# A change to a kernel

A Trainium2 kernel in raw Bass. Each change is traced through the code before it is run; then its result is given, and at the end why.

## The inputs

From the reference program:

~~~python
kernel_name = 'mk_early_fusion_d1_tok_img1024_r4_8daf4b'
~~~

The reference program's inputs, by name, type and shape:

~~~text
x: float32 [32, 3, 96, 96]
txt: float32 [32, 32, 256]
L0_tok_ln1_g: float32 [768]
L0_tok_ln1_b: float32 [768]
L0_tok_W_proj: float32 [768, 256]
L0_tok_b_proj: float32 [256]
L0_tok_ln2_g: float32 [256]
L0_tok_ln2_b: float32 [256]
L0_tok_cls_token: float32 [1, 1, 256]
L0_tok_pos_emb: float32 [1, 37, 256]
L0_attn_q_w: float32 [16, 64, 256]
L0_attn_q_b: float32 [16, 1, 64]
L0_attn_k_w: float32 [16, 64, 256]
L0_attn_k_b: float32 [16, 1, 64]
L0_attn_v_w: float32 [16, 64, 256]
L0_attn_v_b: float32 [16, 1, 64]
L0_attn_l_w: float32 [256, 1024]
L0_attn_l_b: float32 [1, 256]
L0_ffn_w_g: float32 [256, 8]
L0_ffn_c_fc: float32 [8, 256, 1024]
L0_ffn_c_proj: float32 [8, 1024, 256]
~~~

## The kernel

This version passes the check below. Parts that the changes do not touch are left out, as marked.

~~~python
from contextlib import ExitStack
import concourse.bass as bass
from concourse import mybir
F32 = mybir.dt.float32
F32R = mybir.dt.float32r
BF16 = mybir.dt.bfloat16
I32 = mybir.dt.int32
U32 = mybir.dt.uint32
ALU = mybir.AluOpType
ACT = mybir.ActivationFunctionType
AX = mybir.AxisListType.X
BATCH, SEQ, D = 32, 69, 256
NPATCH, NTXT, PD = 36, 32, 768
HEADS, HD = 16, 64
NEXP, FF, TOPK = 8, 1024, 2
# ... lines 16 to 20 left out
KD = D // 128
KP = PD // 128
KF = FF // 128
PAIRS = HEADS // 2
# ... lines 25 to 29 left out
BPG = 4
GROUPS = BATCH // BPG
GT = BPG * SEQ
TPG = 3
TR = GT // TPG
# ... lines 35 to 38 left out
BANKS = 4
UH = HEADS // 2
UP = UH // 2
ROW = D + 1 + NEXP
XT = 6
XR = -(-CAP // (2 * XT)) * 2
SIZES = [min(XR, CAP - t * XR) for t in range(XT)]
HALVES = ((0, XT // 2 * XR), (XT // 2 * XR, CAP))
CHOICES = TOPK * NEXP
PARTS = 2
SPOTS = NEXP * PARTS * XT
# ... lines 50 to 79 left out
class Step:
    def __init__(self, i, k=None, span=1):
        self.i, self.k, self.span = i, k, span
    def of(self, f):
        if self.k is None:
            return f(self.i)
        return self.k * (f(self.i + self.span) - f(self.i)) + f(self.i)
def sweep(eng, body, n, head, tail, span):
# ... lines 88 to 93 left out
    for i in range(n - tail, n):
        body(Step(i))
def wait(eng, sem, step, f):
    assert step.k is None or f(step.i) >= 0
    if step.k is not None or f(step.i) > 0:
        eng.wait_ge(sem, step.of(f))
def wait_apart(eng, sem, step, f):
    wait(eng, sem, step, f)
    if step.k is not None:
# ... lines 103 to 112 stand in the diff
    return range(first[u], first[u + 1])
def group_uses(g, u):
    uses = []
# ... lines 116 to 126 stand in the diff
        uses += [("qkv", g + 1, c) for c in qkv_of(u)]
    return uses
def program(nc, patches, txt, ln1_g, ln1_b, w_proj, b_proj, ln2_g, ln2_b, cls, pos,
            w_qkv, b_qkv, w_l, b_l, w_g, c_fc, c_proj, ident_in, id_parts, out):
    USE = bank_uses()
    x2_dram = nc.dram_tensor("token_rows", (TOKENS, ROW), F32, kind="Internal").ap()
    ctx = ExitStack()
    with ctx:
        def sb(name, shape, dt=F32, stack=ctx):
            return stack.enter_context(nc.sbuf_tensor(name, shape, dt))
        def sem(name):
            return ctx.enter_context(nc.semaphore(name))
        pair = [ctx.enter_context(nc.psum_tensor(f"pair{i}", [128, 2, 512], F32)) for i in range(2)]
        shared = [ctx.enter_context(nc.psum_tensor(f"shared{i}", [128, 512], F32)) for i in range(2)] + [pair[1][:, i, :] for i in range(2)]
        vt_ps = ctx.enter_context(nc.psum_tensor("vt_ps", [128, 512], F32))
        ct_ps = ctx.enter_context(nc.psum_tensor("ct_ps", [128, 512], F32))
        ident = sb("ident", [128, 128])
        held = sb("held", [128, TILES * D])
        rows = held[0:TR, :].rearrange("p (t d) -> p t d", d=D)
# ... lines 146 to 159 left out
        sent = sb("sent", [TR, TPG, ROW])
# ... lines 161 to 166 left out
        gap = sb("gap", [TR, TPG])
# ... lines 168 to 173 left out
        rank = sb("rank", [TR, TPG, CHOICES])
# ... lines 175 to 183 left out
        table = sb("table", [XR, TOPK * NEXP, PARTS, XT])
# ... lines 185 to 188 left out
        bmem = ctx.enter_context(ExitStack())
        wq_hi = sb("wq_hi", [128, KD, NQKV * 128], F32R, bmem)
        wq_lo = sb("wq_lo", [128, KD, NQKV * 128], F32R, bmem)
        wl_hi = sb("wl_hi", [128, PAIRS, D], F32R, bmem)
        wl_lo = sb("wl_lo", [128, PAIRS, D], F32R, bmem)
        qkv = [sb(f"qkv{i}", [128, NQKV, GT], F32, bmem) for i in range(2)]
        ctx_hi = sb("ctx_hi", [128, PAIRS, GT], F32R, bmem)
        ctx_lo = sb("ctx_lo", [128, PAIRS, GT], F32R, bmem)
# ... lines 197 to 202 stand in the diff
        z_row = [sb(f"z_row{i}", [128, D], F32, bmem) for i in range(4)]
        g2_sb = sb("g2_sb", [128, D], F32, bmem)
        b2_sb = sb("b2_sb", [128, D], F32, bmem)
        bp_sb = sb("bp_sb", [2, D], F32, bmem)
# ... lines 207 to 222 left out
        at = PAIRS * D
# ... lines 224 to 229 left out
        with ExitStack() as smem:
            xT_hi = sb("xT_hi", [128, KD, GT], F32R, smem)
            xT_lo = sb("xT_lo", [128, KD, GT], F32R, smem)
            expo = [sb(f"expo{i}", [SEQ, UH, SEQ], F32, smem) for i in range(2)]
            vals = [sb(f"vals{i}", [SEQ, UH, HD], F32, smem) for i in range(2)]
# ... lines 235 to 242 stand in the diff
            n_mv = sb("n_mv", [TR, TPG, 2], F32, smem)
            n_rs = sb("n_rs", [TR, TPG], F32, smem)
            m_stat = sb("m_stat", [TR, TPG, 6], F32, smem)
            m_mv = sb("m_mv", [TR, TPG, 2], F32, smem)
            m_rs = sb("m_rs", [TR, TPG], F32, smem)
        bmem.close()
# ... lines 249 to 261 left out
        s_const, s_wp, s_gain, s_bp, s_small, s_wll, s_pos, s_ident, s_class, s_text = (
            sem(n) for n in ("s_const", "s_wp", "s_gain", "s_bp", "s_small", "s_wll", "s_pos", "s_ident", "s_class", "s_text"))
        s_wql = [sem(f"s_wql{i}") for i in range(6)]
        s_patch = [sem(f"s_patch{i}") for i in range(PBUF)]
        s_rows = [sem(f"s_rows{i}") for i in range(4)]
        s_zeros, s_half, s_masks, s_n_rs, s_m_rs = (
            sem(n) for n in ("s_zeros", "s_half", "s_masks", "s_n_rs", "s_m_rs"))
        s_a_ln, s_a_std, s_z_rs, s_turned, s_stat, s_pT, s_pT_hi, s_pT_lo, s_z, s_z1, s_z_ln, s_zmul, s_zrow = (
            sem(n) for n in ("s_a_ln", "s_a_std", "s_z_rs", "s_turned", "s_stat", "s_pT", "s_pT_hi", "s_pT_lo", "s_z", "s_z1", "s_z_ln",
                             "s_zmul", "s_zrow"))
        s_wp_hi, s_wp_lo, s_wq_hi, s_wq_lo, s_wq_lo2, s_wl_hi, s_wl_lo, s_gb, s_cs, s_sums = (
            sem(n) for n in ("s_wp_hi", "s_wp_lo", "s_wq_hi", "s_wq_lo", "s_wq_lo2", "s_wl_hi", "s_wl_lo", "s_gb", "s_cs", "s_sums"))
        s_full = [sem(f"s_full{i}") for i in range(BANKS)]
        s_free = [sem(f"s_free{i}") for i in range(BANKS)]
        s_h, s_n_ln, s_xn, s_xT_hi, s_xT_lo = (sem(n) for n in ("s_h", "s_n_ln", "s_xn", "s_xT_hi", "s_xT_lo"))
        s_vt, s_score, s_top, s_sub, s_exp, s_zs, s_zi, s_val, s_ctx, s_c_hi, s_c_lo = (
            sem(n) for n in ("s_vt", "s_score", "s_top", "s_sub", "s_exp", "s_zs", "s_zi", "s_val", "s_ctx", "s_c_hi", "s_c_lo"))
        s_h2, s_h2_out, s_m_ln, s_x2 = (sem(n) for n in ("s_h2", "s_h2_out", "s_m_ln", "s_x2"))
        s_pick, s_place, s_found, s_found_ix, s_chosen, s_rank, s_gap, s_egap, s_prob, s_ids, s_sent = (
            sem(n) for n in ("s_pick", "s_place", "s_found", "s_found_ix", "s_chosen", "s_rank", "s_gap", "s_egap",
# ... lines 282 to 287 stand in the diff
        s_xe, s_xe_hi, s_xe_lo, s_mid, s_gelu, s_act_hi, s_act_lo, s_y, s_yrow, s_added = (
            sem(n) for n in ("s_xe", "s_xe_hi", "s_xe_lo", "s_mid", "s_gelu", "s_act_hi", "s_act_lo", "s_y", "s_yrow", "s_added"))
        y_banks = [shared[0], shared[1], pair[0][:, 0, :], pair[0][:, 1, :], shared[0], shared[1]]
        def use(kind, step, shift, c):
            bank = USE[(kind, step.i + shift, c)][0]
            return bank, lambda i: USE[(kind, i + shift, c)][1]
# ... lines 294 to 298 left out
        def _(sp):
# ... lines 300 to 307 left out
            def move_rows(i):
                sp.wait_ge(s_zrow, i + 1)
                for n, m, t, r in PATCH_RUNS[i]:
                    sp.dma_start(rows[r:r + m, t, :], z_row[i % 4][n:n + m, :]).then_inc(s_rows[i % 4], 16)
            sp.dma_start(ident[:, :], ident_in).then_inc(s_ident, 16)
# ... lines 313 to 319 left out
            sp.dma_start(g2_sb[:, :], ln2_g.broadcast_to([128, D])).then_inc(s_small, 16)
            sp.dma_start(b2_sb[:, :], ln2_b.broadcast_to([128, D])).then_inc(s_small, 16)
# ... lines 322 to 344 left out
            sp.dma_start(wg_sb[:, :, :], w_g.rearrange("(k p) n -> p k n", p=128)).then_inc(s_const, 16)
# ... lines 346 to 351 left out
            def stage_b(st):
                g = st.of(lambda i: i)
                wait_apart(sp, s_h2, st, lambda i: i + 1)
                sp.dma_start(out_tile[:, bass.ds(g * TPG, TPG), :], h2[:, :, :]).then_inc(s_h2_out, 16)
# ... lines 356 to 361 left out
            sp.wait_ge(s_full[bank], n)
            sp.wait_ge(s_c_lo, UNITS * GROUPS)
            sp.wait_ge(s_free[0], USE[("logit", GROUPS - 1, 0)][1] - 1)
            load_fc(slice(0, 1))
            load_pj(slice(0, 1))
            def stage_d(st):
                if st.i + 1 < NEXP:
                    nxt = st.of(lambda i: i + 1)
# ... lines 370 to 372 left out
                    load_pj(bass.ds(nxt, 1))
            sweep(sp, stage_d, NEXP, 1, 1, 2)
            sp.wait_ge(s_h2_out, 16 * GROUPS)
            sp.wait_ge(s_added, 16 * XT * NEXP)
        @block.gpsimd
        def _(pool):
# ... lines 379 to 384 stand in the diff
            pool.memset(minus1[:, :], -1.0).then_inc(s_masks, 1)
            pool.wait_ge(s_masks, 3)
            pool.affine_select(out=tri[:, :], in_=tri[:, :], compare_op=ALU.is_gt, fill=0.0, base=0,
                               pattern=[[1, TR]], channel_multiplier=-1).then_inc(s_masks, 1)
# ... lines 389 to 400 left out
            pool.memset(table[:, :, :, :], 0.0).then_inc(s_masks, 1)
# ... lines 402 to 404 left out
            def root(rs, st, ready, f, done):
                wait(pool, ready, st, f)
                pool.tensor_tensor(rs, rs, half[0:rs.shape[0], 0:rs.shape[1]], ALU.pow).then_inc(done, 1)
            x2_tile = x2_dram.rearrange("(t p) d -> p t d", p=TR)
            def add_positions(st, shift):
                g = st.of(lambda i: i + shift)
                r = rows[:, g * TPG:(g + 1) * TPG, 0:D] if st.k is None else rows[:, bass.ds(g * TPG, TPG), 0:D]
                pool.tensor_tensor(r, r, pos_sb[:, :, :], ALU.add).then_inc(s_h, 1)
# ... lines 413 to 426 left out
            def rows_here(last):
                for p in range(4):
                    pool.wait_ge(s_rows[p], moved(p, last))
# ... lines 430 to 455 left out
            def root_mid(st, shift):
                if st.i + shift >= 1:
                    wait_apart(pool, s_sent, st, lambda i: 16 * (i + shift))
                root(m_rs[:, :], st, s_m_ln, lambda i: 3 * (i + shift + 1), s_m_rs)
                g = st.of(lambda i: i + shift)
                t = slice(g * TPG, (g + 1) * TPG) if st.k is None else bass.ds(g * TPG, TPG)
                pool.tensor_copy(sent[:, :, D:D + 1].bitcast(I32), ids[:, t, :]).then_inc(s_ids, 1)
            def weigh(st, shift):
                def before(n):
# ... lines 465 to 470 stand in the diff
                pool.tensor_tensor(prob[:, 0, :], denom[:, :], minus1[0:TR, :], ALU.pow).then_inc(s_prob, 1)
                before(2)
                pool.tensor_tensor(prob[:, 1, :], prob[:, 0, :], e_gap[:, :], ALU.mult).then_inc(s_prob, 1)
                before(3)
                for k in range(TOPK):
                    pool.tensor_tensor(part[:, k, :, :], chosen[:, :, k, :],
                                       prob[:, k, :].unsqueeze(2).broadcast_to([TR, TPG, NEXP]), ALU.mult).then_inc(s_prob, 1)
                before(5)
                pool.tensor_tensor(sent[:, :, D + 1:], part[:, 0, :, :], part[:, 1, :, :], ALU.add).then_inc(s_prob, 1)
            def store_x2(st, shift):
                wait(pool, s_prob, st, lambda i: 6 * (i + shift + 1))
                wait(pool, s_ids, st, lambda i: i + shift + 1)
                wait_apart(pool, s_x2, st, lambda i: i + shift + 1)
                g = st.of(lambda i: i + shift)
                pool.dma_start(x2_tile[:, bass.ds(g * TPG, TPG), :], sent[:, :, :]).then_inc(s_sent, 16)
            def spread(st, shift):
                def before(n):
                    wait(pool, s_spread, st, lambda i: SPREAD * (i + shift) + n)
                g = st.of(lambda i: i + shift)
                t = slice(g * TPG, (g + 1) * TPG) if st.k is None else bass.ds(g * TPG, TPG)
                wait(pool, s_reach, st, lambda i: i + shift + 1)
                pool.tensor_tensor(in_tile[:, :, :], reached[:, :, 0:XT], reached[:, :, 1:XT + 1], ALU.subtract)\
                    .then_inc(s_spread, 1)
                before(1)
                for n in range(PARTS):
                    pool.tensor_tensor(tile_id[:, :, n, :].rearrange("p (t k) s -> p t k s", k=TOPK),
                                       in_tile[:, :, :].rearrange("p (t k) s -> p t k s", k=TOPK),
                                       parts_of[:, t, n:n + 1].unsqueeze(3).broadcast_to([TR, TPG, TOPK, XT]), ALU.mult)\
                        .then_inc(s_spread, 1)
                before(3)
                if st.i + shift >= 1:
                    bank, nth = use("table", st, shift - 1, 0)
                    wait(pool, s_free[bank], st, nth)
                pool.tensor_tensor(in_spot[:, :, :, :],
                                   chosen[:, :, :, :].rearrange("p t k e -> p (t k) e").unsqueeze(3)
                                   .broadcast_to([TR, TPG * TOPK, NEXP, PARTS * XT]),
                                   tile_id[:, :, :, :].rearrange("p c n s -> p c (n s)").unsqueeze(2)
                                   .broadcast_to([TR, TPG * TOPK, NEXP, PARTS * XT]), ALU.mult).then_inc(s_spread, 1)
            def stage_b(st):
# ... lines 510 to 520 left out
                if st.i == GROUPS - 1:
                    pool.wait_ge(s_h2, GROUPS - 3)
                    for i in range(2):
                        pool.memset(xg[i][:, :, :], 0.0).then_inc(s_zeros, 1)
            rows_here(2)
            add_positions(Step(0), 1)
            root_in(Step(0), 1)
            rows_here(PT - 1)
# ... lines 529 to 536 stand in the diff
                wait(pool, s_blank, st, lambda i: i + shift + 1)
                wait_apart(pool, s_found_ix, st, lambda i: i + shift + 1)
                for t, n in enumerate(SIZES):
                    pool.indirect_dma_start(xg[p][0:n, t, :], None, x2_dram,
                                            bass.IndirectOffsetOnAxis(ap=found_ix[p][0:n, t:t + 1].bitcast(U32), axis=0),
                                            bounds_check=TOKENS - 1, oob_is_err=False).then_inc(s_xg[p][t * 2 // XT], 16)
            pool.wait_ge(s_zeros, 3)
            pool.wait_ge(s_sent, 16 * GROUPS)
            fetch(Step(0), 0)
            def stage_d(st):
                p = st.i % 2
                wait_apart(pool, s_added, st, lambda i: 16 * XT * i)
                if st.i == 0:
                    pool.wait_ge(s_h2_out, 16 * GROUPS)
                if st.i + 1 < NEXP:
                    fetch(st, 1)
                for t, n in enumerate(SIZES):
                    wait_apart(pool, s_yrow, st, lambda i: XT * i + t + 1)
                    pool.indirect_dma_start(out, bass.IndirectOffsetOnAxis(ap=xg[p][0:n, t, D:D + 1].bitcast(U32), axis=0),
                                            yrow[p][0:n, t, :], None, bounds_check=TOKENS - 1, oob_is_err=False,
                                            compute_op=ALU.add).then_inc(s_added, 16)
            sweep(pool, stage_d, NEXP, 1, 1, 2)
        @block.scalar
        def _(act):
            def high_patches(i):
# ... lines 562 to 564 left out
                for h in range(2):
                    act.activation(pT_hi[i % 2][:, 3 * h:3 * h + 3, :],
                                   pair[i % 2][:, h, 0:384].rearrange("p (k n) -> p k n", k=3), ACT.Copy).then_inc(s_pT_hi, 1)
            def put_stats(i):
# ... lines 569 to 571 left out
                act.activation(stat_row[i % 2][:, :], vt_ps[0:2, 0:128], ACT.Copy).then_inc(s_stat, 1)
# ... lines 573 to 584 left out
            for k in range(KP):
                act.activation(wp_hi[:, k, :], wp_raw[:, k, :], ACT.Copy, scale=g1_sb[:, k:k + 1]).then_inc(s_wp_hi, 1)
            for i in range(PT):
# ... lines 588 to 594 left out
                if i >= PT - 2:
                    act.wait_ge(s_wll, 16)
                    w = slice((i - PT + 2) * 4, (i - PT + 3) * 4)
                    act.activation(wl_hi[:, w, :], wl_raw[:, w, :], ACT.Copy).then_inc(s_wl_hi, 1)
            scale_rows(PT - 1)
            def put_qkv(st, shift, c):
                bank, nth = use("qkv", st, shift, c)
                wait(act, s_full[bank], st, nth)
                act.activation(qkv[(st.i + shift) % 2][:, c, :], shared[bank][:, 0:GT], ACT.Identity,
                               bias=bq_sb[:, c:c + 1]).then_inc(s_free[bank], 1)
            def put_xT(st, shift):
                for c in range(KD):
                    bank, nth = use("xt", st, shift, c)
                    wait(act, s_full[bank], st, nth)
                    act.activation(xT_hi[:, c, :], shared[bank][:, 0:GT], ACT.Copy).then_inc(s_xT_hi, 1)
# ... lines 610 to 614 left out
            def put_ctx(st, u):
                wait(act, s_ctx, st, lambda i: UNITS * i + u + 1)
                act.activation(ctx_hi[:, UP * (u % 2):UP * (u % 2 + 1), SEQ * (u // 2):SEQ * (u // 2 + 1)],
                               ct_ps[:, 0:UP * SEQ].rearrange("p (k n) -> p k n", k=UP), ACT.Copy)\
                    .then_inc(s_c_hi, 1)
            def put_y(st, shift):
# ... lines 621 to 636 stand in the diff
            for n, c in enumerate(START):
                put_qkv(Step(0), 0, c)
                if n == 11:
                    put_exp(Step(-1), UNITS - 1)
            def stage_b(st):
# ... lines 642 to 649 stand in the diff
                    if u == 0 and before:
                        put_y(st, -1)
                    if u == 0 and more:
                        put_xT(st, 1)
                    if u == UNITS - 1:
# ... lines 655 to 659 left out
                    if u < UNITS - 1:
                        put_ctx(st, u)
                    for c in blocks[-1:]:
                        put_qkv(st, 1, c)
                    if u == 7 and before:
# ... lines 665 to 671 stand in the diff
                wait(act, s_mid, st, lambda i: KF * (i + shift))
                w = slice(q * FF // 4, (q + 1) * FF // 4)
                act.activation(fc_hi[:, :, w], raw_fc[:, :, w], ACT.Copy).then_inc(s_fc_hi, 1)
            def split_pj(st, q):
                wait(act, s_pjl, st, lambda i: 16 * (i + 1))
                wait(act, s_y, st, lambda i: XT * i)
                w = slice(q * KF // 4, (q + 1) * KF // 4)
                act.activation(pj_hi[:, w, :], raw_pj[:, w, :], ACT.Copy).then_inc(s_pj_hi, 1)
            def put_xe(st, shift):
                for n in range(2 * KD):
# ... lines 682 to 685 left out
                    act.activation(xe_hi[:, c, a:b], bank[:, 0:b - a], ACT.Copy).then_inc(s_xe_hi, 1)
# ... lines 687 to 704 left out
        def _(dve):
# ... lines 706 to 744 left out
            def norm_in(st, shift):
                src = rows_of(st, shift)
# ... lines 747 to 760 left out
            def norm_in_end(st, shift):
                src = rows_of(st, shift)
                wait(dve, s_n_rs, st, lambda i: i + shift + 1)
                for t in range(TPG):
                    done = dve.tensor_scalar(xn[:, t, :], src[t], n_mv[:, t, 0:1], n_rs[:, t:t + 1],
# ... lines 766 to 795 left out
            def low_xT(st, shift):
                for c in range(KD):
                    bank, nth = use("xt", st, shift, c)
# ... lines 799 to 801 left out
                    dve.wait_ge(s_xT_lo, st.of(lambda i: KD * (i + shift) + c + 1))
                    dve.sem_inc(s_free[bank], 1)
# ... lines 804 to 813 left out
            def weigh_values(st, u):
                wait(dve, s_exp, st, lambda i: UNITS * i + u + 1)
                dve.tensor_reduce(zsum[:, :], expo[u % 2][:, :, :], AX, ALU.add).then_inc(s_zs, 1)
# ... lines 817 to 821 left out
                zi = zinv[:, :].rearrange("s (e q) -> s q e", e=2).unsqueeze(3).broadcast_to([SEQ, UP, 2, HD])
                dve.tensor_tensor(vals[u % 2][:, :, :].rearrange("s (q e) d -> s q e d", e=2),
                                  vt_ps[0:SEQ, :].rearrange("s (q e d) -> s q e d", e=2, d=HD), zi, ALU.mult)\
                    .then_inc(s_val, 1)
            def low_ctx(st, u):
                at = (slice(None), slice(UP * (u % 2), UP * (u % 2 + 1)), slice(SEQ * (u // 2), SEQ * (u // 2 + 1)))
# ... lines 828 to 842 stand in the diff
                    wait(dve, s_free[bank], st, nth)
                dve.sem_inc(s_h2, 1)
                for t in range(TPG):
                    stats = dve.bn_stats(m_stat[:, t, :], h2[:, t, :])
                stats.then_inc(s_m_ln, 1)
                wait_apart(dve, s_m_ln, st, lambda i: 3 * (i + shift) + 1)
                for t in range(TPG):
# ... lines 850 to 855 stand in the diff
                for t in range(TPG):
                    done = dve.tensor_scalar(sent[:, t, 0:D], h2[:, t, :], m_mv[:, t, 0:1], m_rs[:, t:t + 1],
                                             ALU.subtract, ALU.mult)
# ... lines 859 to 865 stand in the diff
            def pick(st, shift, k):
                at = 6 * k
                src = (logits, rest)[k][:, :, :]
                def before(n):
                    wait(dve, s_pick, st, lambda i: PICKS * (i + shift) + n)
                def wide(ap):
                    return ap.unsqueeze(2).broadcast_to([TR, TPG, NEXP])
                if k == 0:
                    bank, nth = use("logit", st, shift, 0)
                    wait(dve, s_free[bank], st, nth)
                else:
                    before(at)
                dve.tensor_reduce(best[:, k, :], src, AX, ALU.max).then_inc(s_pick, 1)
                before(at + 1)
                dve.tensor_tensor(is_top[:, :, :], src, wide(best[:, k, :]), ALU.is_equal).then_inc(s_pick, 1)
# ... lines 881 to 886 left out
                dve.scalar_tensor_tensor(chosen[:, :, k, :], expert[:, :, :], -float(NEXP), wide(first[:, k, :]),
                                         ALU.add, ALU.is_equal).then_inc(s_pick, 1)
# ... lines 889 to 892 left out
                else:
                    dve.tensor_tensor(chosen_b[:, :, :], chosen[:, :, :, :].rearrange("p t k e -> p t (k e)"),
                                      sign[:, :, :].rearrange("p k e -> p (k e)").unsqueeze(1)
                                      .broadcast_to([TR, TPG, CHOICES]), ALU.mult).then_inc(s_chosen, 1)
            def put_place(st, shift):
                bank, nth = use("rank", st, shift, 0)
                every_choice = [TR, TPG * TOPK, XT + 1]
                def before(n):
                    wait(dve, s_place, st, lambda i: PLACED * (i + shift) + n)
                wait(dve, s_full[bank], st, nth)
                dve.tensor_tensor(rank[:, :, :], shared[bank][0:TR, 0:TPG * CHOICES].rearrange("p (t c) -> p t c", c=CHOICES),
                                  carry[0:TR, :].unsqueeze(1).broadcast_to([TR, TPG, CHOICES]), ALU.add).then_inc(s_rank, 1)
                wait(dve, s_rank, st, lambda i: i + shift + 1)
                dve.tensor_tensor(carry[:, :], carry[:, :], shared[bank][0:XR, TPG * CHOICES:(TPG + 1) * CHOICES], ALU.add)\
                    .then_inc(s_free[bank], 1)
# ... lines 908 to 914 left out
                dve.tensor_tensor(reached[:, :, :], place[:, :].unsqueeze(2).broadcast_to(every_choice),
                                  begins[:, :].unsqueeze(1).broadcast_to(every_choice), ALU.is_ge).then_inc(s_reach, 1)
                wait(dve, s_reach, st, lambda i: i + shift + 1)
                dve.tensor_reduce(tile_no[:, :], reached[:, :, 0:XT], AX, ALU.add).then_inc(s_place, 1)
# ... lines 919 to 922 left out
                dve.tensor_tensor(in_row[:, :, :], row_no[:, :].unsqueeze(2).broadcast_to([TR, TPG * TOPK, XR]),
                                  spot[:, :].unsqueeze(1).broadcast_to([TR, TPG * TOPK, XR]), ALU.is_equal).then_inc(s_in_row, 1)
                wait(dve, s_free[bank], st, nth)
            def add_table(st, shift):
                bank, nth = use("table", st, shift, 0)
                wait(dve, s_full[bank], st, nth)
                flat = table[:, :, :, :].rearrange("p c n s -> p (c n s)")
                dve.tensor_tensor(flat, flat, shared[bank][0:XR, 0:TOPK * SPOTS], ALU.add).then_inc(s_free[bank], 1)
# ... lines 931 to 933 left out
            norm_in_end(Step(0), 1)
            take_max(Step(0), 0)
            def stage_b(st):
                more, before = st.i + 1 < GROUPS, st.i >= 1
                for u in range(UNITS):
                    if u == 0 and st.i == 0:
                        dve.wait_ge(s_masks, 13)
# ... lines 941 to 947 stand in the diff
                    if u == 5 and before:
                        put_logits(st, -1)
                    if u == 1 and st.i >= 2:
                        add_table(st, -2)
                    if u == UNITS - 1:
                        low_ctx(st, u)
                    if u + 1 < UNITS:
# ... lines 955 to 960 stand in the diff
                        norm_mid(st, -1)
                    if u == 3 and before:
                        norm_mid_end(st, -1)
                    if u == 5 and before:
                        pick(st, -1, 0)
                    if u == 6 and before:
                        pick(st, -1, 1)
                    if u == 0 and more:
                        low_xT(st, 1)
                    if u < UNITS - 1:
                        low_ctx(st, u)
# ... lines 972 to 984 stand in the diff
            add_table(last, -1)
            bank, nth = USE[("table", GROUPS - 1, 0)]
            dve.wait_ge(s_free[bank], nth)
            dve.scalar_tensor_tensor(token[:, :, :], table[:, :, 0, :], 128.0, table[:, :, 1, :], ALU.mult, ALU.add)\
                .then_inc(s_found, 1)
            dve.wait_ge(s_found, 2)
            dve.tensor_tensor(second[:, :, :], second[:, :, :], token[:, NEXP:, :], ALU.mult).then_inc(s_found, 1)
# ... lines 992 to 995 left out
            def index(st, shift):
                e = st.of(lambda i: i + shift)
                src = found[:, e, :] if st.k is None else found[:, bass.ds(e, 1), :].rearrange("p o t -> p (o t)")
                dve.tensor_copy(found_ix[(st.i + shift) % 2][:, :], src).then_inc(s_found_ix, 1)
            index(Step(0), 0)
            def low_fc(st, shift, q):
                wait(dve, s_fc_hi, st, lambda i: 4 * (i + shift) + q + 1)
                w = slice(q * FF // 4, (q + 1) * FF // 4)
                dve.tensor_tensor(fc_lo[:, :, w], raw_fc[:, :, w], f32(fc_hi[:, :, w]), ALU.subtract).then_inc(s_fc_lo, 1)
            def low_pj(st, q):
                wait(dve, s_pj_hi, st, lambda i: 4 * i + q + 1)
                w = slice(q * KF // 4, (q + 1) * KF // 4)
                dve.tensor_tensor(pj_lo[:, w, :], raw_pj[:, w, :], f32(pj_hi[:, w, :]), ALU.subtract).then_inc(s_pj_lo, 1)
# ... lines 1009 to 1057 left out
        def _(pe):
            def three(dst, terms, first=True, last=True):
                for n, (l_hi, l_lo, r_hi, r_lo) in enumerate(terms):
                    pe.matmul(dst, l_hi, r_hi, start=(first and n == 0), stop=False)
                    pe.matmul(dst, l_hi, r_lo, start=False, stop=False)
                    done = pe.matmul(dst, l_lo, r_hi, start=False, stop=(last and n == len(terms) - 1))
                return done
            def turn_patches(i):
# ... lines 1066 to 1068 left out
                for k in range(KP):
                    done = pe.transpose(pair[i % 2][:, k // 3, k % 3 * 128:(k % 3 + 1) * 128],
# ... lines 1071 to 1080 left out
            def project(i):
# ... lines 1082 to 1090 left out
                if i == 0:
                    pe.wait_ge(s_gb, 2)
                    for k in range(KP):
                        done = pe.matmul(ct_ps[0:2, 0:D], gain_bias[:, k, :], wp_raw[:, k, :], start=(k == 0), stop=(k == KP - 1))
                    done.then_inc(s_cs, 1)
                    pe.wait_ge(s_sums, 1)
                pe.wait_ge(s_stat, i + 1)
                pe.matmul(shared[p][:, 0:D], stat_row[p][:, :], sums[:, :], start=False, stop=True).then_inc(s_z, 1)
# ... lines 1099 to 1110 left out
            def free(st, kind, shift, c):
                bank, nth = use(kind, st, shift, c)
                wait(pe, s_free[bank], st, lambda i: nth(i) - 1)
                return bank
            def taken(st, kind, shift, blocks):
                for bank in range(BANKS):
# ... lines 1117 to 1125 stand in the diff
                    bank = free(st, "xt", shift, c)
                    for t in range(TPG):
                        done = pe.transpose(shared[bank][:, t * TR:(t + 1) * TR], xn[:, t, c * 128:(c + 1) * 128],
                                            ident[0:TR, 0:TR])
                    done.then_inc(s_full[bank], 1)
            def project_qkv(st, shift, c):
# ... lines 1132 to 1135 left out
                three(shared[bank][:, 0:GT], [(wq_hi[:, k, w], wq_lo[:, k, w], xT_hi[:, k, :], xT_lo[:, k, :])
                                              for k in range(KD)]).then_inc(s_full[bank], 1)
            def turn_values(st, u):
# ... lines 1139 to 1142 left out
                for q, c in enumerate(blocks):
                    done = pe.transpose(vt_ps[0:SEQ, q * 128:(q + 1) * 128],
                                        qkv[st.i % 2][:, c, b * SEQ:(b + 1) * SEQ], ident[:, :])
                done.then_inc(s_vt, 1)
            def score(st, u):
# ... lines 1148 to 1151 left out
                for q in range(UP):
                    for e in range(2):
                        c, r = 2 * (UP * h + q), slice(HD * e, HD * (e + 1))
                        done = pe.matmul(pair[0][0:SEQ, e, q * SEQ:(q + 1) * SEQ], qkv[st.i % 2][r, c + 1, s],
                                         qkv[st.i % 2][r, c, s], start=True, stop=True)
                done.then_inc(s_score, 1)
            def context(st, u):
                wait(pe, s_exp, st, lambda i: UNITS * i + u + 1)
                wait(pe, s_val, st, lambda i: UNITS * i + u + 1)
                wait(pe, s_c_lo, st, lambda i: UNITS * i + u)
                for q in range(UP):
                    for e in range(2):
                        done = pe.matmul(ct_ps[HD * e:HD * (e + 1), q * SEQ:(q + 1) * SEQ], vals[u % 2][:, 2 * q + e, :],
                                         expo[u % 2][:, UP * e + q, :], start=True, stop=True)
# ... lines 1166 to 1200 stand in the diff
                bank = free(st, "rank", shift, 0)
                for t in range(TPG):
                    for b in range(t + 1):
                        pe.matmul(shared[bank][0:TR, t * CHOICES:(t + 1) * CHOICES], (tri[:, :] if b == t else ones[:, 0:TR]),
                                  chosen_b[:, b, :], start=(b == 0), stop=(b == t))
                for b in range(TPG):
                    done = pe.matmul(shared[bank][0:XR, TPG * CHOICES:(TPG + 1) * CHOICES], ones[:, :],
                                     chosen_b[:, b, :], start=(b == 0), stop=(b == TPG - 1))
                done.then_inc(s_full[bank], 1)
            def tabulate(st, shift):
                wait(pe, s_in_row, st, lambda i: i + shift + 1)
                wait(pe, s_spread, st, lambda i: SPREAD * (i + shift + 1))
                bank = free(st, "table", shift, 0)
                for k in range(TOPK):
                    for t in range(TPG):
                        c = t * TOPK + k
                        done = pe.matmul(shared[bank][0:XR, k * SPOTS:(k + 1) * SPOTS], in_row[:, c, :],
                                         in_spot[:, c, :, :].rearrange("p e s -> p (e s)"), start=(t == 0), stop=(t == TPG - 1))
                done.then_inc(s_full[bank], 1)
# ... lines 1220 to 1230 left out
            def stage_b(st):
                more, before = st.i + 1 < GROUPS, st.i >= 1
                for u in range(UNITS):
# ... lines 1234 to 1237 left out
                        score(st, u + 1)
                    elif more:
                        score(Step(st.i + 1, st.k, st.span), 0)
                    if u == 0 and before:
# ... lines 1242 to 1251 stand in the diff
                        count(st, -1)
                    blocks = list(qkv_of(u)) if more else []
                    for c in blocks[:-1]:
                        project_qkv(st, 1, c)
                    context(st, u)
                    if u == 0 and more:
                        turn_x(st, 1, range(1, KD))
                    for c in blocks[-1:]:
# ... lines 1260 to 1270 stand in the diff
                p = (st.i + shift) % 2
                for h in range(2):
                    n = 2 * c + h
                    wait(pe, s_xg[p][h], st, lambda i: 16 * XT // 2 * ((i + shift) // 2 + 1))
                    wait(pe, s_xe_lo, st, lambda i: 2 * KD * (i + shift) + n - 1)
                    for t in range(XT // 2):
                        m = SIZES[3 * h + t]
                        done = pe.transpose((vt_ps, ct_ps)[h][:, t * XR:t * XR + m],
                                            xg[p][0:m, 3 * h + t, c * 128:(c + 1) * 128], ident[0:m, 0:m])
                    done.then_inc(s_xe, 1)
# ... lines 1281 to 1287 left out
            def stage_d(st):
                wait(pe, s_xe_lo, st, lambda i: 2 * KD * (i + 1))
                wait(pe, s_fc_lo, st, lambda i: 4 * (i + 1))
                for f in range(KF):
# ... lines 1292 to 1295 left out
                    for h, (a, b) in enumerate(HALVES):
                        done = three(pair[f % 2][:, h, 0:b - a],
                                     [(fc_hi[:, k, w], fc_lo[:, k, w], xe_hi[:, k, a:b], xe_lo[:, k, a:b]) for k in range(KD)])
                    done.then_inc(s_mid, 1)
# ... lines 1300 to 1302 left out
                for f in range(KF):
                    wait(pe, s_act_lo, st, lambda i: KF * i + f + 1)
                    for t in range(2):
                        done = multiply(st, t, range(f, f + 1))
# ... lines 1307 to 1349 left out
~~~

## The check

Each version is built for the chip and then run in the instruction-level simulator with its race detector on. The run must end, and the outputs must be finite and agree with the reference within bounds. A version can fail by a data race, a semaphore race, a deadlock, NaN or inf, wrong values, a read of memory that it has not written, or a refusal by the build. The simulator fills memory that was never written with NaN and refuses most reads of bytes that still belong to an earlier tile. The race detector takes semaphore waits and drains, with what follows from them, as order. Queue order serves between TensorE's matmuls and transposes, except in the row-tile case below; on another engine it does not order a compute instruction's write after an earlier compute instruction's read, whatever the distance. It also counts as data races, when nothing orders them, two engines on one PSUM bank and 32-partition quadrant, reads included; two matmuls from different row tiles of one tiling mode into one bank and quadrant; and two Pool instructions in which different Q7 cores both read or both write the same 16 partitions, the cores being counted from each operand's start partition. A wait on an engine's compute instruction covers its earlier compute instructions. Most reads of SBUF or PSUM bytes last written under another tensor's name are refused, padding included.

## Change 1, to the kernel above

~~~diff
--- before.py
+++ after.py
@@ -103,10 +103,12 @@
         eng.nop(nofuse=True)
 def bank_uses():
     order = [("xt", 0, c) for c in range(KD)] + [("qkv", 0, c) for c in START]
-    for g in range(GROUPS + 1):
+    for g in range(GROUPS):
         for u in range(UNITS):
             order += group_uses(g, u)
-    order += [("table", GROUPS - 1, 0)]
+    g = GROUPS - 1
+    order += [("table", g - 1, 0), ("proj", g, 0), ("proj", g, 1), ("logit", g, 0), ("ytr", g, 0), ("ytr", g, 1),
+              ("rank", g, 0), ("table", g, 0)]
     return {use: (n % BANKS, n // BANKS + 1) for n, use in enumerate(order)}
 def qkv_of(u):
     first = (0, 0, 5, 8, 12, 15, 19, 22, NQKV)
@@ -116,11 +118,12 @@
     if g >= 1:
         uses += {0: [("proj", g - 1, c) for c in range(KD)],
                  2: [("ytr", g - 1, 0), ("ytr", g - 1, 1)],
-                 4: [("x2t", g - 1, c) for c in range(KD)],
                  5: [("logit", g - 1, 0)],
                  7: [("rank", g - 1, 0)]}.get(u, [])
     if g >= 2 and u == 1:
         uses += [("table", g - 2, 0)]
+    if g == 0 and u == 1:
+        uses += [("mean", 0, 0)]
     if g + 1 < GROUPS:
         if u == 0:
             uses += [("xt", g + 1, c) for c in range(KD)]
@@ -197,6 +200,8 @@
         bq_sb = sb("bq_sb", [128, NQKV], F32, bmem)
         bl_sb = sb("bl_sb", [128, KD], F32, bmem)
         wg_sb = sb("wg_sb", [128, KD, NEXP], F32, bmem)
+        wg_mid = sb("wg_mid", [128, KD, NEXP], F32, bmem)
+        part_of = sb("part_of", [128, 128], F32, bmem)
         z_stat = sb("z_stat", [128, 6], F32, bmem)
         z_mv = [sb(f"z_mv{i}", [128, 2], F32, bmem) for i in range(2)]
         z_rs = [sb(f"z_rs{i}", [128, 1], F32, bmem) for i in range(2)]
@@ -235,8 +240,7 @@
             top = sb("top", [SEQ, UH], F32, smem)
             zsum = sb("zsum", [SEQ, UH], F32, smem)
             zinv = sb("zinv", [SEQ, UH], F32, smem)
-            yT = sb("yT", [128, KD, GT], F32, smem)
-            x2T = sb("x2T", [128, KD, GT], F32, smem)
+            hT = sb("hT", [128, KD, GT], F32, smem)
             xn = sb("xn", [TR, TPG, D], F32, smem)
             h2 = sb("h2", [TR, TPG, D], F32, smem)
             n_stat = sb("n_stat", [TR, TPG, 6], F32, smem)
@@ -282,6 +286,7 @@
                              "s_prob", "s_ids", "s_sent"))
         s_reach, s_in_row, s_spread, s_blank, s_parts = (
             sem(n) for n in ("s_reach", "s_in_row", "s_spread", "s_blank", "s_parts"))
+        s_part_of, s_wg_mid = sem("s_part_of"), sem("s_wg_mid")
         s_fcl, s_pjl, s_fc_hi, s_fc_lo, s_pj_hi, s_pj_lo = (
             sem(n) for n in ("s_fcl", "s_pjl", "s_fc_hi", "s_fc_lo", "s_pj_hi", "s_pj_lo"))
         s_xg = [[sem(f"s_xg{i}_{h}") for h in range(2)] for i in range(2)]
@@ -379,6 +384,7 @@
             pool.memset(half[:, :], -0.5).then_inc(s_half, 1)
             pool.memset(plus_half[:, :], 0.5).then_inc(s_half, 1)
             pool.memset(bp_sb[:, :], 0.0).then_inc(s_bp, 1)
+            pool.memset(part_of[:, :], 1.0 / D).then_inc(s_part_of, 1)
             pool.memset(pos_sb[:, :, :], 0.0).then_inc(s_zeros, 1)
             pool.memset(ones[:, :], 1.0).then_inc(s_masks, 1)
             pool.memset(tri[:, :], 1.0).then_inc(s_masks, 1)
@@ -465,6 +471,8 @@
                     wait(pool, s_prob, st, lambda i: 6 * (i + shift) + n)
                 wait(pool, s_pick, st, lambda i: PICKS * (i + shift + 1))
                 pool.tensor_tensor(gap[:, :], best[:, 1, :], best[:, 0, :], ALU.subtract).then_inc(s_gap, 1)
+                wait(pool, s_gap, st, lambda i: 2 * (i + shift) + 1)
+                pool.tensor_tensor(gap[:, :], gap[:, :], m_rs[:, :], ALU.mult).then_inc(s_gap, 1)
                 wait(pool, s_egap, st, lambda i: i + shift + 1)
                 pool.tensor_tensor(denom[:, :], e_gap[:, :], minus1[0:TR, :], ALU.subtract).then_inc(s_prob, 1)
                 before(1)
@@ -529,8 +537,8 @@
             sweep(pool, stage_b, GROUPS, GROUPS, 0, 2)
             root_mid(Step(GROUPS), -1)
             weigh(Step(GROUPS), -1)
+            spread(Step(GROUPS), -1)
             store_x2(Step(GROUPS), -1)
-            spread(Step(GROUPS), -1)
             def fetch(st, shift):
                 p = (st.i + shift) % 2
                 pool.memset(xg[p][:, :, D:D + 1].bitcast(I32), FAR).then_inc(s_blank, 1)
@@ -621,16 +629,11 @@
                 for c in range(KD):
                     bank, nth = use("proj", st, shift, c)
                     wait(act, s_full[bank], st, nth)
-                    act.activation(yT[:, c, :], shared[bank][:, 0:GT], ACT.Identity,
+                    act.activation(hT[:, c, :], shared[bank][:, 0:GT], ACT.Identity,
                                    bias=bl_sb[:, c:c + 1]).then_inc(s_free[bank], 1)
             def put_gap(st, shift):
-                wait(act, s_gap, st, lambda i: i + shift + 1)
+                wait(act, s_gap, st, lambda i: 2 * (i + shift + 1))
                 act.activation(e_gap[:, :], gap[:, :], ACT.Exp).then_inc(s_egap, 1)
-            def put_x2T(st, shift):
-                for c in range(KD):
-                    bank, nth = use("x2t", st, shift, c)
-                    wait(act, s_full[bank], st, nth)
-                    act.activation(x2T[:, c, :], shared[bank][:, 0:GT], ACT.Copy).then_inc(s_free[bank], 1)
             act.wait_ge(s_const, 48)
             put_xT(Step(0), 0)
             act.wait_ge(s_wl_lo, 2)
@@ -642,8 +645,6 @@
                 more, before = st.i + 1 < GROUPS, st.i >= 1
                 for u in range(UNITS):
                     blocks = list(qkv_of(u)) if more else []
-                    if u == 4 and before:
-                        put_x2T(st, -1)
                     ahead = 3 if u == 1 else 2
                     for c in blocks[:-1][:ahead]:
                         put_qkv(st, 1, c)
@@ -665,7 +666,6 @@
                         put_gap(st, -1)
             sweep(act, stage_b, GROUPS, GROUPS, 0, 2)
             put_y(Step(GROUPS), -1)
-            put_x2T(Step(GROUPS), -1)
             put_gap(Step(GROUPS), -1)
             def split_fc(st, shift, q):
                 wait(act, s_fcl, st, lambda i: 16 * (i + shift + 1))
@@ -828,15 +828,21 @@
                 wait(dve, s_c_hi, st, lambda i: UNITS * i + u + 1)
                 dve.tensor_tensor(ctx_lo[at], ct_ps[:, 0:UP * SEQ].rearrange("p (k n) -> p k n", k=UP),
                                   f32(ctx_hi[at]), ALU.subtract).then_inc(s_c_lo, 1)
-            def residual(st, shift):
-                g = st.of(lambda i: i + shift)
+            def middle_gates():
+                bank, nth = USE[("mean", 0, 0)]
+                dve.wait_ge(s_full[bank], nth)
+                dve.tensor_tensor(wg_mid[:, :, :], wg_sb[:, :, :],
+                                  shared[bank][:, 0:NEXP].unsqueeze(1).broadcast_to([128, KD, NEXP]), ALU.subtract)\
+                    .then_inc(s_wg_mid, 1)
+                dve.wait_ge(s_wg_mid, 1)
+                dve.sem_inc(s_free[bank], 1)
+            def take_rows(st, shift):
                 parts = ((0, 1), (1, TPG))
                 for n, (a, b) in enumerate(parts):
                     bank, nth = use("ytr", st, shift, n)
                     wait(dve, s_full[bank], st, nth)
-                    src = rows[:, g * TPG + a:g * TPG + b, 0:D] if st.k is None else rows[:, bass.ds(g * TPG + a, b - a), 0:D]
-                    dve.tensor_tensor(h2[:, a:b, :], shared[bank][0:TR, 0:(b - a) * D].rearrange("p (t d) -> p t d", d=D),
-                                      src, ALU.add).then_inc(s_free[bank], 1)
+                    dve.tensor_copy(h2[:, a:b, :], shared[bank][0:TR, 0:(b - a) * D].rearrange("p (t d) -> p t d", d=D))\
+                        .then_inc(s_free[bank], 1)
             def norm_mid(st, shift):
                 for n in range(2):
                     bank, nth = use("ytr", st, shift, n)
@@ -850,6 +856,7 @@
                     stats = dve.bn_aggr(m_mv[:, t, :], m_stat[:, t, :])
                 stats.then_inc(s_m_ln, 1)
                 wait(dve, s_m_ln, st, lambda i: 3 * (i + shift) + 2)
+                wait(dve, s_gap, st, lambda i: 2 * (i + shift))
                 dve.tensor_scalar(m_rs[:, :], m_mv[:, :, 1], EPS, None, ALU.add).then_inc(s_m_ln, 1)
             def norm_mid_end(st, shift):
                 wait(dve, s_m_rs, st, lambda i: i + shift + 1)
@@ -859,7 +866,8 @@
                 done.then_inc(s_x2, 1)
             def put_logits(st, shift):
                 bank, nth = use("logit", st, shift, 0)
-                wait(dve, s_h2_out, st, lambda i: 16 * (i + shift + 1))
+                if st.i < GROUPS:
+                    wait(dve, s_h2_out, st, lambda i: 16 * (i + shift + 1))
                 wait(dve, s_full[bank], st, nth)
                 dve.tensor_copy(logits[:, :, :], shared[bank][0:TR, 0:TPG * NEXP].rearrange("p (t e) -> p t e", e=NEXP))\
                     .then_inc(s_free[bank], 1)
@@ -941,7 +949,7 @@
                     if u == 1 and st.i + 2 < GROUPS:
                         norm_in(st, 2)
                     if u == 2 and before:
-                        residual(st, -1)
+                        take_rows(st, -1)
                     weigh_values(st, u)
                     if u == 4 and st.i + 2 < GROUPS:
                         norm_in_end(st, 2)
@@ -955,6 +963,8 @@
                         take_max(st, u + 1)
                     elif more:
                         take_max(Step(st.i + 1, st.k, st.span), 0)
+                    if u == 1 and st.i == 0:
+                        middle_gates()
                     if u == 7 and before:
                         put_place(st, -1)
                     if u == 2 and before:
@@ -972,13 +982,13 @@
             sweep(dve, stage_b, GROUPS, GROUPS, 0, 2)
             last = Step(GROUPS)
             add_table(last, -2)
-            residual(last, -1)
-            norm_mid(last, -1)
-            norm_mid_end(last, -1)
             put_logits(last, -1)
             pick(last, -1, 0)
             pick(last, -1, 1)
+            take_rows(last, -1)
+            norm_mid(last, -1)
             put_place(last, -1)
+            norm_mid_end(last, -1)
             wide = [XR, NEXP, XT]
             dve.tensor_tensor(second[:, :, :], place_of[:, :, :], carry[:, 0:NEXP].unsqueeze(2).broadcast_to(wide), ALU.is_ge)\
                 .then_inc(s_found, 1)
@@ -1117,9 +1127,6 @@
                     mine = [c for c in blocks if USE[(kind, st.i + shift, c)][0] == bank]
                     if mine:
                         wait(pe, s_free[bank], st, lambda i: USE[(kind, i + shift, mine[-1])][1])
-            def ready(st, kind, nxt, shift):
-                if use(kind, st, shift, KD - 1)[0] != use(nxt, st, shift, 0)[0]:
-                    taken(st, kind, shift, [KD - 1])
             def turn_x(st, shift, blocks=range(KD)):
                 wait(pe, s_xn, st, lambda i: i + shift + 1)
                 for c in blocks:
@@ -1166,35 +1173,38 @@
                 done.then_inc(s_ctx, 1)
             def project_out(st, shift):
                 wait(pe, s_c_lo, st, lambda i: UNITS * (i + shift + 1))
+                wait(pe, s_h, st, lambda i: i + shift + 1)
                 for c in range(KD):
                     bank = free(st, "proj", shift, c)
                     w = slice(c * 128, (c + 1) * 128)
                     three(shared[bank][:, 0:GT], [(wl_hi[:, k, w], wl_lo[:, k, w], ctx_hi[:, k, :], ctx_lo[:, k, :])
-                                                  for k in range(PAIRS)]).then_inc(s_full[bank], 1)
+                                                  for k in range(PAIRS)], last=False)
+                    for t in range(TPG):
+                        done = pe.matmul(shared[bank][:, t * TR:(t + 1) * TR], rows[:, (st.i + shift) * TPG + t, w],
+                                         ident[0:TR, 0:TR], start=False, stop=(t == TPG - 1))
+                    done.then_inc(s_full[bank], 1)
+            def average_gates():
+                bank = free(Step(0), "mean", 0, 0)
+                pe.wait_ge(s_part_of, 1)
+                for c in range(KD):
+                    done = pe.matmul(shared[bank][:, 0:NEXP], part_of[:, :], wg_sb[:, c, :], start=(c == 0), stop=(c == KD - 1))
+                done.then_inc(s_full[bank], 1)
             def turn_y(st, shift):
-                ready(st, "proj", "ytr", shift)
+                taken(st, "proj", shift, range(KD))
                 for n, tiles in enumerate((range(1), range(1, TPG))):
                     bank = free(st, "ytr", shift, n)
                     for t in tiles:
                         for c in range(KD):
                             at = (t - tiles[0]) * D + c * 128
-                            done = pe.transpose(shared[bank][0:TR, at:at + 128], yT[:, c, t * TR:(t + 1) * TR], ident[:, :])
-                    done.then_inc(s_full[bank], 1)
-            def turn_x2(st, shift):
-                wait(pe, s_x2, st, lambda i: i + shift + 1)
-                for c in range(KD):
-                    bank = free(st, "x2t", shift, c)
-                    for t in range(TPG):
-                        done = pe.transpose(shared[bank][:, t * TR:(t + 1) * TR], sent[:, t, c * 128:(c + 1) * 128],
-                                            ident[0:TR, 0:TR])
+                            done = pe.transpose(shared[bank][0:TR, at:at + 128], hT[:, c, t * TR:(t + 1) * TR], ident[:, :])
                     done.then_inc(s_full[bank], 1)
             def logit(st, shift):
-                ready(st, "x2t", "logit", shift)
+                taken(st, "proj", shift, range(KD))
                 bank = free(st, "logit", shift, 0)
                 for t in range(TPG):
                     for c in range(KD):
-                        done = pe.matmul(shared[bank][0:TR, t * NEXP:(t + 1) * NEXP], x2T[:, c, t * TR:(t + 1) * TR],
-                                         wg_sb[:, c, :], start=(c == 0), stop=(c == KD - 1))
+                        done = pe.matmul(shared[bank][0:TR, t * NEXP:(t + 1) * NEXP], hT[:, c, t * TR:(t + 1) * TR],
+                                         wg_mid[:, c, :], start=(c == 0), stop=(c == KD - 1))
                 done.then_inc(s_full[bank], 1)
             def count(st, shift):
                 wait(pe, s_chosen, st, lambda i: i + shift + 1)
@@ -1242,10 +1252,10 @@
                         project_out(st, -1)
                     if u == 1 and st.i >= 2:
                         tabulate(st, -2)
+                    if u == 1 and st.i == 0:
+                        average_gates()
                     if u == 0 and more:
                         turn_x(st, 1, range(1))
-                    if u == 4 and before:
-                        turn_x2(st, -1)
                     if u == 5 and before:
                         logit(st, -1)
                     if u == 7 and before:
@@ -1260,11 +1270,10 @@
                         project_qkv(st, 1, c)
             sweep(pe, stage_b, GROUPS, GROUPS, 0, 2)
             last = Step(GROUPS)
+            tabulate(last, -2)
             project_out(last, -1)
-            tabulate(last, -2)
+            logit(last, -1)
             turn_y(last, -1)
-            turn_x2(last, -1)
-            logit(last, -1)
             count(last, -1)
             tabulate(last, -1)
             def turn_slots(st, shift, c):
~~~

### Trace

1. Hunks in order.
- `bank_uses`: loop shortened to `GROUPS`, explicit tail list; `x2t` gone, `("mean", 0, 0)` added at g=0, u=1.
- SBUF: `wg_mid`, `part_of` added; `yT`, `x2T` replaced by `hT`. Semaphores `s_part_of`, `s_wg_mid`.
- Pool: memset of `part_of`; second `gap` instruction (times `m_rs`); tail `spread` before `store_x2`.
- ACT: `put_y` writes `hT`; `put_gap` waits 2 per group; `put_x2T` removed.
- DVE: `middle_gates`; `residual` becomes the copy `take_rows`; `norm_mid` waits `s_gap`; `put_logits` skips `s_h2_out` in the tail; tail reordered.
- PE: `project_out` adds `rows`; `average_gates`; `turn_y` and `logit` wait for both `proj` banks; `turn_x2` removed; tail reordered.

2. Mathematics. `part_of` holds 1/D, so `average_gates` puts the column mean of `wg_sb` in every partition. `hT` times (`wg_sb` minus that mean) equals (h minus mean h) times `wg_sb`. Dividing by the standard deviation is positive and leaves the top two unchanged. The gap is multiplied by `m_rs` before `Exp`. Only rounding differs.

3. Do PE issue order and bank numbers agree? With UNITS 8, GROUPS 8 and 24 qkv blocks, the start takes n=0 to 25. At g=0: `xt` 26, 27; `mean` 28 (bank 0, nth 8); qkv 29 to 33 at u=1. PE issues `average_gates` before that unit's blocks, as listed. g=0 has 27 uses, g=1 has 32, g=2 to 6 have 33, g=7 has 7. The tail is `table(6)` 257, `proj` 258 and 259, `logit` 260, `ytr` 261 and 262, `rank` 263, `table(7)` 264. PE's tail calls follow this exactly. The 33 would not repeat banks in a rolled loop, but stage_b is swept with head `GROUPS`, so steps are static.

4. SP names a fixed bank: `sp.wait_ge(s_free[0], USE[("logit", GROUPS - 1, 0)][1] - 1)`. n=260 is bank 0, nth 66, so it waits for 65, which is reached when `rank(6)` at 256 is freed. It can be met. What it guards lies partly in omitted lines; the printed neighbours also wait for `s_c_lo` at the last unit and for a full bank.

5. Can `mean` stall? PE's n=32 needs `s_free[0]` at 8, from `middle_gates`. DVE reaches it after `take_max(st, 2)`, whose `score(st, 2)` PE issues before `average_gates`. ACT's first three blocks at u=1 are 29, 30, 31, issued before 32. No printed cycle exists.

6. Operands of `mean`. `part_of` is fully written and waited by `s_part_of`. `wg_sb` comes by `s_const`; ACT waits 48 before `put_xT`, and PE's later work follows from that. DVE takes one PSUM input and one SBUF input. DVE waits `s_wg_mid` before `sem_inc(s_free[bank], 1)`, and PE passes that count at n=32, so `logit` in iteration 1 finds `wg_mid` finished.

7. `project_out`: `three(..., last=False)` opens with start over all 276 columns, and three [92,128] by [92,92] matmuls add into columns 0–91, 92–183, 184–275. The Trainium skill (PSUM page) says a matmul without the first flag adds where the bit is set; all those bits are set. K=92 starts at partition 0, so no second row tile arises. `wait(pe, s_h, st, lambda i: i + shift + 1)` follows the Pool addition that writes those rows. For group 7 the tiles are 21 to 23, within `held`.

8. Are `rows` overwritten before PE reads them? Pool clears `xg` after `s_h2` reaches 5. `s_h2` for a group follows `take_rows`, which follows `ytr`, which PE issues after that group's row matmuls. The new read is earlier than the old DVE read, so the same wait covers it.

9. `hT`: `turn_y` calls `taken(st, "proj", shift, range(KD))`, which waits on both banks, 2 and 3 at 65 in the tail. The next `put_y` waits for a full `proj` bank, whose increment covers PE's earlier `logit` reads. That closes reuse.

10. `gap` and `m_rs`. Tail `pick` no longer follows `norm_mid_end`; does the multiply see the root? Pool issues `root_mid` before `weigh`, and `wait(pool, s_gap, st, lambda i: 2 * (i + shift) + 1)` waits on the subtraction, covering the earlier power. The next overwrite of `m_rs` waits for `2 * (i + shift)`: 0, skipped, at first; 6 for group 3; 14 for group 7. ACT waits 2, 8, 16 for the same groups. Pool's next subtraction comes after its earlier `s_egap` wait.

11. Tail `pick(last, ...)` overwrites `best` and `chosen` without the old `s_m_rs` wait before it. Could Pool still read group 6? `add_table(last, -2)` waits for `table(6)`, and `tabulate` waited for `SPREAD * 7`, so Pool's spread of group 6 is finished, with the instructions before it. Pool's loop order is in omitted lines; the tail puts `weigh` before `spread`, and spread needs `put_place`, which follows both picks. The chain covers it in that order.

12. Tail `h2`: `take_rows(last)` writes after the loop's `put_logits` waited `s_h2_out` at 112, the store of group 6. Keeping the wait for 128 before `take_rows` would stall; it is skipped as `st.i` equals `GROUPS`. `norm_mid` still waits both `ytr` frees before reading `h2`.

13. With that wait gone, ACT may pass `put_gap(last)` and start `split_fc` while `h2` is still read by DVE and the store. Does `fc_hi` overlay `h2`? The layout is omitted. `wq`, `wl`, `qkv` and `ctx` come to 136192 bytes ahead of `smem`; fc and pj raw, high and low take 49152. Nothing printed places `fc_hi` on `h2`.

14. Tail progress: `tabulate(6)` frees bank 1 for `ytr`; `proj` to ACT; `logit` to `put_logits`, picks; `ytr` to `norm_mid`, giving `s_m_ln` 24; Pool `root_mid`, `weigh`; `count` to `put_place`; then `norm_mid_end`, `spread`, `store_x2`. Each wait has an earlier producer. `spread` needs `s_reach`, which does not depend on `store_x2`.

15. Forecast: no printed line breaks. The riskiest new access is the tail overwrite of `best` and `chosen` ahead of `s_m_rs`, closed by `add_table(last, -2)` through `wait(pe, s_spread, ...)`. What remains is the omitted overlay of expert buffers. A pass is expected.

Verdict before the run: it passes the check (chance of passing: 77 in 100).

### Result

The version passed the check. It also gave the right result on a Trainium2 chip.

## Why change 1 passed

A near version deadlocked:

~~~text
DeadlockException: Deadlock detected!
simulate(): machine quiescent with 42 timeline(s) still parked — deadlock:
  core 0 I-1038: parked on SemWait { wait: SyncWait { sync_type: semaphore, id: 153, ant_name: Some("s_full0"), wait_mode: sem_ge_imm, wait_value: Some(9), wait_reg: None }, receive_overhead_ns: 8 }
  core 0 I-155: parked on SemWait { wait: SyncWait { sync_type: semaphore, id: 177, ant_name: Some("s_h2"), wait_mode: sem_ge_imm, wait_value: Some(1), wait_reg: None }, receive_overhead_ns: 0 }
[cut]
~~~

From that version to this one:

~~~diff
--- before.py
+++ after.py
@@ -951,6 +951,4 @@
                     if u == 2 and before:
                         take_rows(st, -1)
-                    if u == 2 and st.i == 0:
-                        middle_gates()
                     weigh_values(st, u)
                     if u == 4 and st.i + 2 < GROUPS:
@@ -966,4 +964,6 @@
                     elif more:
                         take_max(Step(st.i + 1, st.k, st.span), 0)
+                    if u == 1 and st.i == 0:
+                        middle_gates()
                     if u == 7 and before:
                         put_place(st, -1)
~~~

The easiest place to break was the release of the `mean` bank. `("mean", 0, 0)` is use 28: bank 0, count 8. The next use of bank 0 is 32, the fourth qkv block of unit 1, so PE cannot start it until `dve.sem_inc(s_free[bank], 1)` in `middle_gates()` brings `s_free0` to 8. PE issues that block in `for c in blocks[:-1]:`, ahead of `context(st, u)`.

In this version DVE runs `middle_gates()` in unit 1, after `take_max(st, u + 1)` and before `low_ctx(st, u)`. What it needs there is already on PE's queue: `score(st, u + 1)` precedes `average_gates()`.

The near version called it in unit 2, behind unit 1's `low_ctx`. That waits on `s_c_hi`, hence on `put_ctx`, hence on `context` of unit 1, which sits behind the blocked projection: a closed cycle. The message fits: `s_full0` waited at 9 is use 32, 32 // 4 + 1, never filled. I-1038 is likely ACT's `put_qkv`; I-155, waiting for `s_h2` at 1, is a victim.

The deciding rule, from code and message: a bank's release must not stand on its queue behind a wait for work queued after the bank's next use. The lines where `project_qkv` would wait for its bank are left out; the count in the message and the cure by the moved call agree with such a wait.

The trace in hindsight. The forecast was right. Step 5 decided it: it set PE's need for `s_free[0]` at 8 against the place of `middle_gates` after `take_max(st, 2)`. It did not say that `low_ctx(st, 1)` comes next on DVE and would close the cycle if put first, nor did it test `weigh_values` of unit 1. The closing step ranked the tail overwrite of `best` and `chosen` as riskier.

No step's conclusion is false. One clause of step 14 is wrong as worded: `add_table(last, -2)`, not `tabulate(6)`, increments `s_free` of bank 1.

Steps 3, 5, 6, 8, 11 and 13 rested partly on left-out lines: `sweep`, ACT's unit order, the `s_const` loads, Pool's loop order and the buffer layout. The pass shows that the check finds no fault in the layout doubt of step 13 or the order of step 11; the chip run adds a right result.

To carry over. When a change adds a use to a rotating set of PSUM banks, find the bank's next use and check that the instruction releasing it stands, on its own queue, ahead of every wait that depends on work queued behind that next use.
